# A change to a kernel

A Trainium2 kernel in raw Bass. Each change is traced through the code before it is run; then its result is given, and at the end why.

## The inputs

From the reference program:

~~~python
kernel_name = 'mk_metaformer_d4_conv_nchw384_r4_38385e'
~~~

The reference program's inputs, by name, type and shape:

~~~text
x: float32 [16, 96, 16, 16]
L0_conv_w_large: float32 [96, 1, 13, 13]
L0_conv_w_small: float32 [96, 1, 3, 3]
L0_conv_g_l: float32 [96]
L0_conv_b_l: float32 [96]
L0_conv_m_l: float32 [96]
L0_conv_v_l: float32 [96]
L0_conv_g_s: float32 [96]
L0_conv_b_s: float32 [96]
L0_conv_m_s: float32 [96]
L0_conv_v_s: float32 [96]
L0_conv_g_i: float32 [96]
L0_conv_b_i: float32 [96]
L0_conv_m_i: float32 [96]
L0_conv_v_i: float32 [96]
L0_ffn_gate_w: float32 [96, 4]
L0_ffn_gate_b: float32 [4]
L0_ffn_w1: float32 [4, 96, 384]
L0_ffn_b1: float32 [4, 384]
L0_ffn_w2: float32 [4, 384, 96]
L0_ffn_b2: float32 [4, 96]
L1_conv_Wq: float32 [96, 24]
L1_conv_q_scale: float32 [96]
L1_conv_q_bias: float32 [96]
L1_conv_Wk: float32 [96, 96]
L1_conv_k_scale: float32 [96]
L1_conv_k_bias: float32 [96]
L1_conv_Wv: float32 [192, 96]
L1_conv_v_scale: float32 [192]
L1_conv_v_bias: float32 [192]
L1_conv_Wp: float32 [24, 192]
L1_conv_p_scale: float32 [24]
L1_conv_p_bias: float32 [24]
L1_conv_Wo: float32 [96, 24]
L1_conv_o_scale: float32 [96]
L1_conv_o_bias: float32 [96]
L1_ffn_gate_w: float32 [96, 4]
L1_ffn_gate_b: float32 [4]
L1_ffn_w1: float32 [4, 96, 384]
L1_ffn_b1: float32 [4, 384]
L1_ffn_w2: float32 [4, 384, 96]
L1_ffn_b2: float32 [4, 96]
L2_conv_w_v: float32 [96, 1, 3, 3]
L2_conv_b_v: float32 [96]
L2_conv_w_q: float32 [96, 1, 3, 3]
L2_conv_b_q: float32 [96]
L2_conv_w_k: float32 [96, 1, 3, 3]
L2_conv_b_k: float32 [96]
L2_conv_w_off1: float32 [96, 1, 3, 3]
L2_conv_b_off1: float32 [96]
L2_conv_ln_g: float32 [96]
L2_conv_ln_b: float32 [96]
L2_conv_w_off2: float32 [2, 96]
L2_conv_w_out: float32 [96, 96]
L2_ffn_gate_w: float32 [96, 4]
L2_ffn_gate_b: float32 [4]
L2_ffn_w1: float32 [4, 96, 384]
L2_ffn_b1: float32 [4, 384]
L2_ffn_w2: float32 [4, 384, 96]
L2_ffn_b2: float32 [4, 96]
L3_conv_wq_dw: float32 [96, 1, 3, 3]
L3_conv_wq_bn_g: float32 [96]
L3_conv_wq_bn_b: float32 [96]
L3_conv_wq_bn_m: float32 [96]
L3_conv_wq_bn_v: float32 [96]
L3_conv_wq_pw: float32 [128, 96]
L3_conv_wkv_dw: float32 [96, 1, 3, 3]
L3_conv_wkv_bn_g: float32 [96]
L3_conv_wkv_bn_b: float32 [96]
L3_conv_wkv_bn_m: float32 [96]
L3_conv_wkv_bn_v: float32 [96]
L3_conv_wkv_pw: float32 [256, 96]
L3_conv_wo: float32 [96, 128]
L3_conv_bo: float32 [96]
L3_ffn_W1: float32 [384, 96]
L3_ffn_b1: float32 [384]
L3_ffn_W2: float32 [96, 384]
L3_ffn_b2: float32 [96]
~~~

## The kernel

This version passes the check below. Parts that the changes do not touch are left out, as marked.

~~~python
from contextlib import ExitStack
import numpy as np
# ... lines 3 to 8 stand in the diff
P = 128
C = 96
CB = C + 1
NI = 16
SIDE = 16
PIX = SIDE * SIDE
NT = NI * PIX // P
HALF = C // 2
KL, KS = 13, 3
GC = P // SIDE
NG = C // GC
NE, HID = 4, 4 * C
KC = HID // P
GT = 4
GW = GT * P
HEADS, KD, DH = 6, 16, 32
DS = C // 4
BN_EPS = 1e-5
def wait(eng, sem, count):
    if isinstance(count, int) and count <= 0:
        return
    eng.wait_ge(sem, count)
class Chain:
    def __init__(self, eng, sem, start=0):
        self.eng, self.sem, self.start, self.n = eng, sem, start, 0
    def sync(self, ins):
        ins.then_inc(self.sem, 1)
        self.n += 1
        self.eng.wait_ge(self.sem, self.start + self.n)
def layernorm_stats(dve, chain, tiles, stats, mean, var, eps, rows=P):
    n = len(tiles)
    for j, tile in enumerate(tiles):
        last = dve.bn_stats(stats[0:rows, j, :], tile)
    chain.sync(last)
    s = stats[0:rows, 0:n, :]
    dve.tensor_tensor(mean[0:rows, 0:n], s[:, :, 1], s[:, :, 4], ALU.subtract)
    chain.sync(dve.tensor_tensor(var[0:rows, 0:n], s[:, :, 2], s[:, :, 5], ALU.add))
    dve.scalar_tensor_tensor(out=mean[0:rows, 0:n], in0=mean[0:rows, 0:n], scalar=0.25,
                             in1=mean[0:rows, 0:n], op0=ALU.mult, op1=ALU.mult)
    chain.sync(dve.tensor_scalar(var[0:rows, 0:n], var[0:rows, 0:n], 1.0 / C, eps, ALU.mult, ALU.add))
    chain.sync(dve.tensor_tensor(var[0:rows, 0:n], var[0:rows, 0:n], mean[0:rows, 0:n], ALU.add))
def layernorm_apply(dve, chain, tiles, outs, stats, mean, rstd, rows=P):
    n = len(tiles)
    s = stats[0:rows, 0:n, :]
    chain.sync(dve.tensor_tensor(mean[0:rows, 0:n], s[:, :, 1], s[:, :, 4], ALU.add))
    chain.sync(dve.tensor_scalar(mean[0:rows, 0:n], mean[0:rows, 0:n], 0.5, None, ALU.mult))
    for j, (tile, out) in enumerate(zip(tiles, outs)):
        last = dve.tensor_scalar(out, tile, mean[0:rows, j:j + 1], rstd[0:rows, j:j + 1],
                                 ALU.subtract, ALU.mult)
    return last
# ... lines 59 to 66 stand in the diff
        return self.nc.alloc_semaphore(name=f"{self.tag}_{name}")
def l0_conv(nc, T, A):
    with ExitStack() as ctx:
        s = Scope(nc, ctx, "l0c")
        x0 = s.sb("x0", [P, NT, C])
        xn = s.sb("xn", [P, 2, C, SIDE])
        xt = s.sb("xt", [P, NG, NI, SIDE])
        band = s.sb("band", [P, NG, KL, SIDE])
        band_s = s.sb("band_s", [P, NG, KS, SIDE])
        full = s.sb("full", [P, NG * KL, GC, SIDE])
        bn = s.sb("bn", [P, 4, 3, NG])
        inv = s.sb("inv", [P, 3, NG])
        shift = s.sb("shift", [P, 3, NG])
        eye = s.sb("eye", [P, SIDE])
        eyes = s.sb("eyes", [P, NG, SIDE])
        own = s.sb("own", [P, GC])
        mhalf = s.sb("mhalf", [P, 3 * NG])
        stats = s.sb("stats", [P, NT, 6])
        mean = s.sb("mean", [P, NT])
        var = s.sb("var", [P, NT])
        rstd = s.sb("rstd", [P, NT])
        conv = s.sb("conv", [P, 2, PIX])
        back = s.sb("back", [P, 2, SIDE, C])
        backB = s.sb("backB", [P, NT, C])
        tp = [s.psum(f"tp{i}", [P, 512]) for i in range(2)]
        cp = [s.psum(f"cp{i}", [P, 512]) for i in range(2)]
        bp = [s.psum(f"bp{i}", [P, 512]) for i in range(2)]
        x0_in, w_in, res_in, ident_in = (s.sem(n) for n in ("x0_in", "w_in", "res_in", "ident_in"))
        mhalf_set, v_eps, bn_pow, ln_var, ln_rstd = (s.sem(n) for n in
            ("mhalf_set", "v_eps", "bn_pow", "ln_var", "ln_rstd"))
        dve_step, band_done, full_act, full_dve, xn_done = (s.sem(n) for n in
            ("dve_step", "band_done", "full_act", "full_dve", "xn_done"))
        turned, xt_done, conv_done, conv_out, back_done, back_out = (s.sem(n) for n in
            ("turned", "xt_done", "conv_done", "conv_out", "back_done", "back_out"))
        stored, reread = s.sem("stored"), s.sem("reread")
        block = ctx.enter_context(nc.Block())
        @block.sync
        def _(sp):
# ... lines 105 to 107 left out
            for n, (w1, w2, gw, b2) in enumerate(T["moe"]):
                sp.dma_start(w1[:, :, :], A[f"w1_{n}"]).then_inc(T["moe_in"][n], 16)
                sp.dma_start(w2[:, :, :], A[f"w2_{n}"]).then_inc(T["moe_in"][n], 16)
                sp.dma_start(gw[:, :], A[f"gw_{n}"]).then_inc(T["moe_in"][n], 16)
                sp.dma_start(b2[:, :, :], A[f"b2_{n}"]).then_inc(T["moe_in"][n], 16)
# ... lines 113 to 128 left out
        def _(act):
# ... lines 130 to 135 left out
            for k in range(0, GC, 2):
                act.activation(full[:, :, k, :], band[:, :, :, :].rearrange("p g r x -> p (g r) x"), ACT.Copy,
                               scale=own[:, k:k + 1]).then_inc(full_act, 1)
            for g2 in range(NG // 2):
                act.wait_ge(turned, g2 + 1)
                act.activation(xt[:, 2 * g2:2 * g2 + 2, :, :].rearrange("p g i r -> p (g i r)"), tp[g2 % 2][:, :],
                               ACT.Copy).then_inc(xt_done, 1)
# ... lines 143 to 149 left out
        def _(dve):
            chain = Chain(dve, dve_step)
            dve.wait_ge(w_in, 80)
            chain.sync(dve.tensor_scalar(shift[:, :, :], bn[:, 3, :, :], BN_EPS, None, ALU.add))
# ... lines 154 to 156 left out
            layernorm_stats(dve, chain, tiles, stats, mean, var, 1e-6)
# ... lines 158 to 161 left out
            chain.sync(dve.tensor_tensor(shift[:, :, :], bn[:, 1, :, :], shift[:, :, :], ALU.subtract))
            chain.sync(dve.tensor_tensor(shift[:, 0, :], shift[:, 0, :], shift[:, 1, :], ALU.add))
            chain.sync(dve.tensor_tensor(shift[:, 0, :], shift[:, 0, :], shift[:, 2, :], ALU.add))
# ... lines 165 to 172 left out
            chain.sync(dve.tensor_tensor(inner, inner, sv, ALU.add))
            chain.sync(dve.tensor_tensor(band[:, :, KL // 2, :], band[:, :, KL // 2, :], eyes[:, :, :], ALU.add))
            dve.sem_inc(band_done, 1)
            dve.wait_ge(ln_rstd, 1)
            layernorm_apply(dve, chain, tiles, [xn[:, t // SIDE, :, t % SIDE] for t in range(NT)],
                            stats, mean, rstd).then_inc(xn_done, 1)
# ... lines 179 to 189 left out
            dve.tensor_tensor(T["X"][:, :, :], T["X"][:, :, :], backB[:, :, :], ALU.add)
        @block.tensor
        def _(pe):
            ident = T["ident"]
            pe.wait_ge(ident_in, 16)
            pe.wait_ge(xn_done, 1)
            for g2 in range(NG // 2):
                if g2 >= 2:
                    pe.wait_ge(xt_done, g2 - 1)
                for k in range(4):
                    g, h = 2 * g2 + k // 2, k % 2
                    last = pe.transpose(tp[g2 % 2][:, k * P:(k + 1) * P], xn[:, h, GC * g:GC * (g + 1), :]
                                        .rearrange("p c x -> p (c x)"), ident[:, :])
                last.then_inc(turned, 1)
            pe.wait_ge(full_act, GC // 2)
            pe.wait_ge(full_dve, 1)
            def conv_group(g):
                pe.wait_ge(xt_done, g // 2 + 1)
# ... lines 208 to 210 left out
                order = [KL // 2] + [r for r in range(KL) if r != KL // 2]
                for n, r in enumerate(order):
                    d = r - KL // 2
                    lo, hi = max(0, -d), min(SIDE, SIDE - d)
                    last = pe.matmul(out[:, :, lo:hi], full[:, g * KL + r, :, :].rearrange("p c x -> p (c x)"),
                                     xt[:, g, :, lo + d:hi + d], start=(n == 0), stop=(n == KL - 1))
                last.then_inc(conv_done, 1)
            def turn_back(g):
                pe.wait_ge(conv_out, g + 1)
                if g >= 2:
                    pe.wait_ge(back_out, g - 1)
                for h in range(2):
                    last = pe.transpose(bp[g % 2][:, h * P:(h + 1) * P], conv[:, g % 2, h * P:(h + 1) * P],
                                        ident[:, :])
                last.then_inc(back_done, 1)
            conv_group(0)
            for g in range(NG):
                if g + 1 < NG:
                    conv_group(g + 1)
                turn_back(g)
def moe(nc, T, A, layer):
    w1, w2, gw, b2 = T["moe"][layer]
    X, ident = T["X"], T["ident"]
    STEPS = NT // GT
# ... lines 235 to 242 stand in the diff
        var = s.sb("var", [P, GT])
        rstd = s.sb("rstd", [P, GT])
        mhalf = s.sb("mhalf", [P, GT])
        euler = s.sb("euler", [P, GT * NE])
        smax = s.sb("smax", [P, GT])
        logit = s.sb("logit", [P, GT, NE])
# ... lines 249 to 264 stand in the diff
            pool.memset(euler[:, :], float(np.e)).then_inc(consts, 1)
            pool.wait_ge(consts, 1)
            def rstd_of(g):
                pool.wait_ge(var_done, g + 1)
                pool.tensor_tensor(rstd[:, :], var[:, :], mhalf[:, :], ALU.pow).then_inc(rstd_done, 1)
            def exp_of(g):
                pool.wait_ge(logit_done, g + 1)
                pool.tensor_tensor(prob[:, :, :], euler[:, :].rearrange("p (t e) -> p t e", e=NE),
                                   logit[:, :, :], ALU.pow).then_inc(exp_done, 1)
            with pool.Fori(0, STEPS) as g:
                rstd_of(g)
# ... lines 276 to 319 stand in the diff
                    last = dve.tensor_tensor(rank[:, :, d:NE], rank[:, :, d:NE], ahead, ALU.add)
# ... lines 321 to 373 stand in the diff
                for k in range(KC):
                    n = e * KC + k
                    if k == 0:
# ... lines 377 to 420 stand in the diff
                        n = e * KC + k
# ... lines 422 to 447 stand in the diff
    with ExitStack() as ctx:
        s = Scope(nc, ctx, "l1c")
        wq = s.sb("wq", [CB, 2, P])
        wk = s.sb("wk", [CB, 2, P])
        qk_sb = s.sb("qk_sb", [P, 2, 2, 2])
        wv = s.sb("wv", [CB, H * DH])
        sv = s.sb("sv", [C, H * DH])
        wp = s.sb("wp", [C, 2, DS])
        sp_ = s.sb("sp", [DS, 2])
        wo = s.sb("wo", [DS, C])
        wx = s.sb("wx", [CB, C])
        so = s.sb("so", [C, C])
        xn = s.sb("xn", [P, 2, 2, C])
        xi = s.sb("xi", [CB, 2, PIX])
        qs = s.sb("qs", [P, 2, 2, PIX])
        ks = s.sb("ks", [P, 2, 2, PIX])
        vs = s.sb("vs", [P, 2, 2, H * DH])
        prob = s.sb("prob", [P, 2, 2, PIX])
        pt = s.sb("pt", [P, 2, 2, PIX])
        nmax = s.sb("nmax", [P, 2, 2])
        sums = s.sb("sums", [P, 2, H, 2])
        rinv = s.sb("rinv", [P, 2, H])
        ro = s.sb("ro", [P, 2, H * DH])
        rt = s.sb("rt", [C, 2, PIX])
        u = s.sb("u", [DS, PIX])
        stats = s.sb("stats", [P, 2, 6])
# ... lines 474 to 482 left out
        names = ("w_in", "consts", "w_ready", "var_done", "rstd_done", "dve_step", "xn_done", "scored", "maxed",
                 "exped", "turned", "pt_done", "valued", "ro_done", "m1_in", "m2_in", "m1_out", "m2_out")
        (w_in, consts, w_ready, var_done, rstd_done, dve_step, xn_done, scored, maxed,
         exped, turned, pt_done, valued, ro_done, m1_in, m2_in, m1_out, m2_out) = (s.sem(n) for n in names)
        block = ctx.enter_context(nc.Block())
# ... lines 488 to 490 left out
        def images(eng, body):
# ... lines 492 to 494 left out
            with eng.Fori(1, NB // 2 - 1) as i:
# ... lines 496 to 498 left out
        def tokens_n(b):
            return 3 * b + 1 if isinstance(b, int) and b <= 1 else 4 * b
        def tail_n(b):
            return 4 * NB if isinstance(b, int) and b == NB - 1 else 4 * b + 7
        def keys_n(b):
            return b + 1 if isinstance(b, int) and b <= 1 else 3 * b - 1
        def wp_n(b):
            return 3 * NB - 1 if isinstance(b, int) and b == NB - 1 else 3 * b + 3
        @block.sync
        def _(sp):
            for t, name in loads:
                sp.dma_start(t[tuple(slice(None) for _ in t.shape)], A[name]).then_inc(w_in, 16)
        @block.gpsimd
        def _(pool):
            pool.memset(mhalf[:, :], -0.5).then_inc(consts, 1)
            pool.wait_ge(consts, 1)
            with pool.Fori(0, NB) as b:
                pool.wait_ge(var_done, b + 1)
                pool.tensor_tensor(rstd[:, :], var[:, :], mhalf[:, :], ALU.pow).then_inc(rstd_done, 1)
        @block.vector
        def _(dve):
            PREP, TAIL = 6, 4
            def ln(b, p, start):
                chain = Chain(dve, dve_step, start)
                tiles = [X[:, 2 * b + t, :] for t in range(2)]
                layernorm_stats(dve, chain, tiles, stats, mean, var, 1e-6)
                dve.sem_inc(var_done, 1)
                wait(dve, rstd_done, b + 1)
                layernorm_apply(dve, chain, tiles, [xn[:, p, t, :] for t in range(2)], stats, mean, rstd
                                ).then_inc(xn_done, 1)
                assert chain.n == PREP
            def row_max(b, h):
# ... lines 531 to 533 left out
                dve.tensor_reduce(nmax[:, h % 2, :], sc_ps[h % 2][:, :].rearrange("p (t m) -> p t m", t=2),
                                  AX.X, ALU.max, negate=True).then_inc(maxed, 1)
            def turned_out(b, h):
                n = H * b + h
                wait(dve, turned, n + 1)
                wait(dve, valued, n - 1)
                dve.tensor_copy(pt[:, h % 2, :, :].rearrange("p m n -> p (m n)"), tr_ps[h % 2][:, :]
                                ).then_inc(pt_done, 1)
            def norm_heads(b, p, start):
                chain = Chain(dve, dve_step, start)
# ... lines 544 to 552 left out
            def wp_out(b):
                wait(dve, m2_in, wp_n(b))
                dve.tensor_scalar(u[:, :], m2[0:DS, 0:PIX], sp_[:, 0:1], sp_[:, 1:2], ALU.mult, ALU.add
                                  ).then_inc(m2_out, 1)
            def wo_out(b):
                wait(dve, m2_in, wp_n(b) + 1)
                for t in range(2):
                    x = X[:, 2 * b + t, :]
                    last = dve.scalar_tensor_tensor(out=x, in0=m2[:, t * C:(t + 1) * C], scalar=0.0, in1=x,
                                                    op0=ALU.max, op1=ALU.add)
                last.then_inc(m2_out, 1)
            def tokens_out(b, p):
                wait(dve, m1_in, tokens_n(b))
                if not isinstance(b, int) or b >= 2:
                    wait(dve, m2_in, wp_n(b - 2) + 1)
                dve.tensor_scalar(xi[0:C, p, :], m1[0:C, 0:PIX], 1.0, None, ALU.mult).then_inc(m1_out, 1)
            def keys_out(b, p):
                wait(dve, m2_in, keys_n(b))
                wait(dve, scored, H * (b - 1))
                dve.tensor_scalar(ks[:, p, 0, :], m2[:, 0:PIX], qk_sb[:, 0, 1, 0:1], qk_sb[:, 1, 1, 0:1],
                                  ALU.mult, ALU.add)
                dve.tensor_scalar(ks[0:2 * DH, p, 1, :], m2[0:2 * DH, PIX:2 * PIX], qk_sb[0:2 * DH, 0, 1, 1:2],
                                  qk_sb[0:2 * DH, 1, 1, 1:2], ALU.mult, ALU.add).then_inc(m2_out, 1)
            def at(b, part):
                if part == "heads":
                    return PREP + PREP + (b - 1) * (PREP + 1)
                return PREP + b * (PREP + 1) if isinstance(b, int) and b == 0 else PREP + PREP + (b - 1) * (
                    PREP + 1) + 1
            def body(b, p, first, last):
                row_max(b, 1)
                turned_out(b, 0)
                if not first:
                    norm_heads(b - 1, 1 - p, at(b, "heads"))
                row_max(b, 2)
                if not last:
                    ln(b + 1, 1 - p, at(b, "ln"))
                turned_out(b, 1)
                row_max(b, 3)
                turned_out(b, 2)
                if not first:
                    wp_out(b - 1)
                row_max(b, 4)
                turned_out(b, 3)
                if not last:
                    tokens_out(b + 1, 1 - p)
                if not first:
                    wo_out(b - 1)
                row_max(b, 5)
                turned_out(b, 4)
# ... lines 602 to 604 left out
                turned_out(b, 5)
            dve.memset(xi[C:CB, :, :], 1.0)
# ... lines 607 to 619 left out
        def _(act):
            def exps(b, p, h):
                n = H * b + h
                act.wait_ge(maxed, n + 1)
                wait(act, turned, n - 1)
                if h == 0:
                    wait(act, ro_done, b - 1)
                for t in range(2):
                    act.activation(prob[:, h % 2, t, :], sc_ps[h % 2][:, t * PIX:(t + 1) * PIX], ACT.Exp,
                                   bias=nmax[:, h % 2, t:t + 1], accum_out=sums[:, p, h, t:t + 1]).then_inc(exped, 1)
            def heads_out(b):
                wait(act, m1_in, tail_n(b))
                wait(act, m2_in, wp_n(b - 1))
                act.activation(rt[:, :, :].rearrange("p a n -> p (a n)"), m1[0:C, :], ACT.Copy).then_inc(m1_out, 1)
# ... lines 634 to 640 left out
            def values_out(b, p):
                wait(act, m1_in, tokens_n(b) + 2)
                wait(act, valued, H * (b - 1))
                act.activation(vs[:, p, :, :].rearrange("p t c -> p (t c)"), m1[:, 0:2 * H * DH], ACT.Copy
                               ).then_inc(m1_out, 1)
            def body(b, p, first, last):
                exps(b, p, 1)
                if not first:
# ... lines 649 to 665 left out
        def _(pe):
# ... lines 667 to 677 left out
            def turn(b, h):
                n = H * b + h
                pe.wait_ge(exped, 2 * (n + 1))
                wait(pe, pt_done, n - 1)
                for t in range(2):
                    for m in range(2):
                        last = pe.transpose(tr_ps[h % 2][:, m * PIX + t * P:m * PIX + (t + 1) * P],
                                            prob[:, h % 2, t, m * P:(m + 1) * P], ident[:, :])
                last.then_inc(turned, 1)
# ... lines 687 to 719 left out
            def turn_tokens(b, p):
                wait(pe, xn_done, b + 1)
# ... lines 722 to 741 left out
            def body(b, p, first, last):
                scores(b, p, 1)
                turn(b, 0)
                if not first:
                    values(b - 1, 1 - p, H - 1)
                scores(b, p, 2)
                turn(b, 1)
                values(b, p, 0)
                if not first:
                    turn_heads(b - 1)
                scores(b, p, 3)
                turn(b, 2)
                values(b, p, 1)
                if not first:
                    mix_heads(b - 1)
                scores(b, p, 4)
                turn(b, 3)
                if not first:
# ... lines 760 to 764 left out
                turn(b, 4)
# ... lines 766 to 772 left out
                turn(b, 5)
# ... lines 774 to 789 left out
QP = PIX // 4
KP = KPIX // 4
HG = P // HC2
# ... lines 793 to 796 left out
def l2_sample(nc, T, A, R):
    X, ident = T["X"], T["ident"]
    Q, K, V = R["Q"], R["K"], R["V"]
    TAPS = KS * KS
    with ExitStack() as ctx:
        s = Scope(nc, ctx, "l2s")
# ... lines 803 to 813 left out
        on = s.sb("on", [P, C])
# ... lines 815 to 821 left out
        stats = s.sb("stats", [P, 2, 6])
# ... lines 823 to 830 left out
        tp, qp, kp, op, fp, gp, vp, sp_ = (s.psum(n, [P, 512]) for n in
                                           ("tp", "qp", "kp", "op", "fp", "gp", "vp", "sp"))
        names = ("w_in", "consts", "diag_done", "var_done", "rstd_done", "ovar_done", "orstd_done", "dve_step",
                 "xn_done", "turned", "xp_done", "q_in", "q_out", "k_in", "k_out", "off_in", "off_out",
                 "on_in", "on_done", "og_in", "og_out", "pos_in", "pos_out", "th_done", "dist_done", "hat_done",
                 "bil_done", "val_done", "vt_in", "vt_out", "smp_in", "smp_out")
        S = {n: s.sem(n) for n in names}
        block = ctx.enter_context(nc.Block())
# ... lines 839 to 841 left out
        def _(sp):
            for t, name in loads:
                sp.dma_start(t[tuple(slice(None) for _ in t.shape)], A[name]).then_inc(S["w_in"], 16)
        @block.gpsimd
        def _(pool):
# ... lines 847 to 849 left out
            pool.memset(mhalf[:, :], -0.5).then_inc(S["consts"], 1)
            pool.wait_ge(S["consts"], 1)
            def tokens_rstd(b):
                wait(pool, S["var_done"], b + 1)
                pool.tensor_tensor(rstd[:, :], var[:, :], mhalf[:, :], ALU.pow).then_inc(S["rstd_done"], 1)
# ... lines 855 to 859 left out
            with pool.Fori(0, NI - 1) as b:
# ... lines 861 to 863 left out
        STATS, APPLY, TAPS_A, TAPS_B = 4, 2, 5, 3
        EACH = TAPS_A + STATS + TAPS_B + APPLY
        def images(eng, body):
# ... lines 867 to 869 left out
            with eng.Fori(1, NI // 2 - 1) as i:
# ... lines 871 to 874 left out
        def _(dve):
            def ln_stats(b, chain):
                layernorm_stats(dve, chain, [X[:, 2 * b + t, :] for t in range(2)], stats, mean, var, 1e-6)
                dve.sem_inc(S["var_done"], 1)
            def ln_apply(b, chain):
                wait(dve, S["rstd_done"], b + 1)
                wait(dve, S["turned"], b)
                layernorm_apply(dve, chain, [X[:, 2 * b + t, :] for t in range(2)], [xn[:, t, :] for t in range(2)],
                                stats, mean, rstd).then_inc(S["xn_done"], 1)
# ... lines 884 to 889 left out
            def body(b, p, last):
                chain = Chain(dve, S["dve_step"], STATS + APPLY + b * (STATS + APPLY + EACH))
                if not (isinstance(b, int) and b == 0):
# ... lines 893 to 896 left out
                for t in range(TAPS):
                    image = xp[:, p, t // KS:t // KS + SIDE, t % KS:t % KS + SIDE]
                    if t == 0:
                        ins = dve.tensor_scalar(v3, image, taps[:, 3, 0:1], bias[:, 3:4], ALU.mult, ALU.add)
                    else:
                        ins = dve.scalar_tensor_tensor(out=v3, in0=image, scalar=taps[:, 3, t:t + 1], in1=v3,
                                                       op0=ALU.mult, op1=ALU.add)
# ... lines 904 to 921 left out
                dve.tensor_tensor(pos[:, :, :], gp[:, 0:2 * KPIX].rearrange("p (a n) -> p a n", a=2), ref[:, :, :],
                                  ALU.add).then_inc(S["pos_out"], 1)
                assert chain.n == EACH + (0 if last else STATS + APPLY) - 0, chain.n
            dve.wait_ge(S["w_in"], 16 * len(loads))
            dve.wait_ge(S["consts"], 1)
            chain = Chain(dve, S["dve_step"])
# ... lines 928 to 936 left out
        def _(act):
            def tokens_out(b, p):
                wait(act, S["turned"], b + 1)
                wait(act, S["k_in"], b - 1)
                wait(act, S["val_done"], b - 1)
                act.activation(xp[:, p, 1:SIDE + 1, 1:SIDE + 1],
                               tp[0:C, 0:PIX].rearrange("c (y x) -> c y x", x=SIDE), ACT.Copy
                               ).then_inc(S["xp_done"], 1)
            def sampled_out(b):
                wait(act, S["smp_in"], b + 1)
                act.activation(V[:, b, :], sp_[0:C, 0:KPIX], ACT.Copy).then_inc(S["smp_out"], 1)
            def body(b, p, last):
# ... lines 949 to 957 left out
                if not (isinstance(b, int) and b == 0):
# ... lines 959 to 976 left out
            act.wait_ge(S["consts"], 1)
# ... lines 978 to 981 left out
        def _(pe):
            def turn(b):
                wait(pe, S["xn_done"], b + 1)
                wait(pe, S["xp_done"], b)
                for t in range(2):
                    ins = pe.transpose(tp[0:C, t * P:(t + 1) * P], xn[:, t, :], ident[:, :])
                ins.then_inc(S["turned"], 1)
# ... lines 989 to 1003 left out
            def body(b, p, last):
# ... lines 1005 to 1013 left out
                if not (isinstance(b, int) and b == 0):
                    sample(b - 1)
                if not last:
                    turn(b + 1)
# ... lines 1018 to 1026 left out
                for k in range(2):
                    ins = pe.matmul(gp[:, k * KPIX:(k + 1) * KPIX], woff[:, k, :], og[:, :], start=True, stop=True)
                ins.then_inc(S["pos_in"], 1)
            pe.wait_ge(S["w_in"], 16 * len(loads))
            turn(0)
# ... lines 1032 to 1034 left out
def l2_mix(nc, T, A, R):
    X, ident = T["X"], T["ident"]
    Q, K, V = R["Q"], R["K"], R["V"]
    with ExitStack() as ctx:
        s = Scope(nc, ctx, "l2m")
# ... lines 1040 to 1049 left out
        at = s.sb("at", [HG * KP, 2, N3 * QP])
# ... lines 1051 to 1056 left out
        S = {n: s.sem(n) for n in names}
        block = ctx.enter_context(nc.Block())
# ... lines 1059 to 1073 left out
        def _(dve):
# ... lines 1075 to 1097 left out
            with dve.Fori(1, NI // 2) as i:
# ... lines 1099 to 1104 left out
            for n in range(NT // GT):
                dve.wait_ge(S["y_in"], n + 1)
                x = X[:, GT * n:GT * (n + 1), :].rearrange("p t c -> p (t c)")
                dve.tensor_tensor(x, yp[n % 2][:, 0:GT * C], x, ALU.add).then_inc(S["y_out"], 1)
        @block.scalar
        def _(act):
            for g, j in PARTS[6:]:
                ins = act.activation(rows(qr, g, j, QP), chans(Q, g, j, QP), ACT.Copy)
            ins.then_inc(S["moved_act"], 1)
            def body(b, p):
                wait(act, S["at_in"], b + 1)
                wait(act, S["o_in"], b - 1)
                act.activation(at[:, p, :], ap_[p][0:HG * KP, 0:N3 * QP], ACT.Copy).then_inc(S["at_out"], 1)
                wait(act, S["o_in"], b + 1)
                act.activation(orow[:, b, :, :], op[p][:, 0:N3 * QP].rearrange("p (g m) -> p g m", g=N3), ACT.Copy
# ... lines 1120 to 1179 left out
QG = 5
GI = NI // QG
TG = GI * PIX // P
QB, Q_EPS = 128.0, 1e-5
def l3_conv(nc, T, A):
    X, ident = T["X"], T["ident"]
    TAPS = KS * KS
    VW = INNER + INNER + C
    with ExitStack() as ctx:
# ... lines 1189 to 1215 left out
        stats = s.sb("stats", [P, 2, 6])
# ... lines 1217 to 1220 left out
        tp, qp, cp, kv0, kv1, pp, zp, yp = (s.psum(n, [P, 512]) for n in
# ... lines 1222 to 1226 left out
        S = {n: s.sem(n) for n in names}
# ... lines 1228 to 1239 left out
        def _(sp):
            for t, name in loads:
                sp.dma_start(t[tuple(slice(None) for _ in t.shape)], A[name]).then_inc(S["w_in"], 16)
        @block.gpsimd
        def _(pool):
            pool.memset(xp[:, :, :, :], 0.0)
            pool.memset(ones[:, :], 1.0)
            pool.memset(mhalf[:, :], -0.5).then_inc(S["consts"], 1)
            pool.wait_ge(S["consts"], 1)
            pool.wait_ge(S["v_eps"], 1)
            pool.tensor_tensor(inv[:, :], shift[:, :], mhalf[0:C, :], ALU.pow).then_inc(S["bn_pow"], 1)
            with pool.Fori(0, NI) as b:
                pool.wait_ge(S["var_done"], b + 1)
                pool.tensor_tensor(rstd[:, :], var[:, :], mhalf[:, :], ALU.pow).then_inc(S["rstd_done"], 1)
        STATS, APPLY = 4, 2
        EACH = TAPS + 2
        @block.vector
        def _(dve):
            def ln_stats(b, chain):
                layernorm_stats(dve, chain, [X[:, 2 * b + t, :] for t in range(2)], stats, mean, var, 1e-6)
                dve.sem_inc(S["var_done"], 1)
            def ln_apply(b, chain):
                wait(dve, S["rstd_done"], b + 1)
                wait(dve, S["turned"], b)
                layernorm_apply(dve, chain, [X[:, 2 * b + t, :] for t in range(2)], [xn[:, t, :] for t in range(2)],
                                stats, mean, rstd).then_inc(S["xn_done"], 1)
            def output(b):
                wait(dve, S["y_in"], b + 1)
                x = X[:, bass.ds(2 * b, 2), :].rearrange("p t c -> p (t c)")
                dve.tensor_tensor(x, yp[:, 0:2 * C], x, ALU.add).then_inc(S["y_out"], 1)
            def body(b, p, last):
# ... lines 1271 to 1308 left out
                dve.tensor_tensor(z[:, :, :].rearrange("p t c -> p (t c)"), pp[:, INNER:3 * INNER],
                                  prod[:, :, :].rearrange("p t c -> p (t c)"), ALU.subtract).then_inc(S["z_out"], 1)
# ... lines 1311 to 1328 left out
            base = chain.n
# ... lines 1330 to 1343 left out
        def _(act):
            def tokens_out(b, p):
                wait(act, S["turned"], b + 1)
# ... lines 1347 to 1351 left out
            def body(b, p, last):
# ... lines 1353 to 1355 left out
                act.activation(q[:, :], tp[:, 0:PIX], ACT.Copy).then_inc(S["q_out"], 1)
# ... lines 1357 to 1372 left out
        def _(pe):
            def turn(b):
                wait(pe, S["xn_done"], b + 1)
                wait(pe, S["q_out"], b)
                for t in range(2):
                    ins = pe.transpose(tp[0:C, t * P:(t + 1) * P], xn[:, t, :], ident[:, :])
                ins.then_inc(S["turned"], 1)
            def body(b, p, last):
# ... lines 1381 to 1391 left out
                pe.matmul(tp[:, 0:PIX], wq[:, :], yq[:, :], start=True, stop=True).then_inc(S["q_in"], 1)
# ... lines 1393 to 1434 left out
            pe.wait_ge(S["consts"], 1)
            pe.matmul(pp[:, 0:1], ones[:, :], dtot[:, :], start=True, stop=True).then_inc(S["m0_in"], 1)
def l3_ffn(nc, T, A, out):
    X, ident = T["X"], T["ident"]
    R1, R2 = HID // QG, C // QG
    TOKS = TG * P
    with ExitStack() as ctx:
        s = Scope(nc, ctx, "l3f")
        w1 = s.sb("w1", [CB, HID])
        w2 = s.sb("w2", [P, KC, C])
        b2 = s.sb("b2", [P, C])
# ... lines 1446 to 1450 left out
        xt = s.sb("xt", [CB, TOKS])
# ... lines 1452 to 1457 left out
        stats = s.sb("stats", [P, TG, 6])
# ... lines 1459 to 1462 left out
        tp = [s.psum(f"tp{i}", [P, 512]) for i in range(2)]
        up = [s.psum(f"up{i}", [P, 512]) for i in range(4)]
        mp = s.psum("mp", [P, 512])
        gp = s.psum("gp", [P, 512])
# ... lines 1467 to 1469 left out
        S = {n: s.sem(n) for n in names}
# ... lines 1471 to 1475 left out
        def _(sp):
            for t, name in loads:
                sp.dma_start(t[tuple(slice(None) for _ in t.shape)], A[name]).then_inc(S["w_in"], 16)
# ... lines 1479 to 1484 left out
        def _(pool):
            pool.memset(ones[:, :], 1.0)
            pool.memset(mhalf[:, :], -0.5).then_inc(S["consts"], 1)
            pool.wait_ge(S["consts"], 1)
            with pool.Fori(0, QG) as g:
                pool.wait_ge(S["var_done"], g + 1)
                pool.tensor_tensor(rstd[:, :], var[:, :], mhalf[:, :], ALU.pow).then_inc(S["rstd_done"], 1)
        @block.vector
        def _(dve):
            LN, QUANT = 6, 14
            def ln(g, chain):
                tiles = [X[:, TG * g + j, :] for j in range(TG)]
                layernorm_stats(dve, chain, tiles, stats, mean, var, 1e-5)
                dve.sem_inc(S["var_done"], 1)
                wait(dve, S["rstd_done"], g + 1)
                wait(dve, S["turned"], g)
                layernorm_apply(dve, chain, tiles, [xn[:, j, :] for j in range(TG)], stats, mean, rstd
                                ).then_inc(S["xn_done"], 1)
# ... lines 1503 to 1555 left out
            for k in range(KC):
                part = w2[:, k, 0:QG * R2].rearrange("p (g r) -> p g r", g=QG)
# ... lines 1558 to 1564 left out
            for k in range(KC):
                part = w2[:, k, 0:QG * R2].rearrange("p (g r) -> p g r", g=QG)
# ... lines 1567 to 1579 left out
            base = chain.n
# ... lines 1581 to 1585 left out
        def _(act):
            act.wait_ge(S["centred"], 1)
            act.activation(sg[0:C, 0, :], w1[0:C, :], ACT.Sign).then_inc(S["signs"], 1)
            act.activation(sg[:, 1, 0:KC * C], w2[:, :, :].rearrange("p k c -> p (k c)"), ACT.Sign
                           ).then_inc(S["signs"], 1)
            def body(g, last):
                wait(act, S["turned"], g + 1)
                wait(act, S["up_in"], 2 * KC * g)
                act.activation(xt[0:C, 0:512], tp[0][0:C, :], ACT.Copy)
                act.activation(xt[0:C, 512:TOKS], tp[1][0:C, 0:TB], ACT.Copy).then_inc(S["xt_done"], 1)
                wait(act, S["down_in"], g)
                for m in range(2 * KC):
                    wait(act, S["up_max"], 2 * KC * g + m + 1)
                    k, lo, n = m // 2, 512 * (m % 2), (512, TB)[m % 2]
                    act.activation(hid[:, k, lo:lo + n], up[m % 4][:, 0:n], ACT.Copy).then_inc(S["up_out"], 1)
                for k in range(KC):
                    wait(act, S["clipped"], KC * g + k + 1)
                    act.activation(hid[:, k, :], hid[:, k, :], ACT.Gelu).then_inc(S["hid_done"], 1)
# ... lines 1604 to 1608 left out
        def _(pe):
            def top_of(g, k):
# ... lines 1611 to 1613 left out
                pe.matmul(gp[:, 0:1], ones[0:1, :], top[:, k:k + 1], start=True, stop=True).then_inc(S["top_in"], 1)
            def body(g, last):
                wait(pe, S["xn_done"], g + 1)
# ... lines 1617 to 1619 left out
                ins.then_inc(S["turned"], 1)
                wait(pe, S["xt_done"], g + 1)
# ... lines 1622 to 1627 left out
                wait(pe, S["hid_done"], KC * (g + 1))
# ... lines 1629 to 1635 left out
            pe.wait_ge(S["consts"], 1)
# ... lines 1637 to 1644 left out
def build(nc, A, out, phases=PHASES, load_x=False):
    with ExitStack() as ctx:
        s = Scope(nc, ctx, "all")
        T = {"X": s.sb("X", [P, NT, C]), "ident": s.sb("ident", [P, P])}
# ... lines 1649 to 1651 left out
        T["moe_in"] = [s.sem(f"moe_in{n}") for n in range(3)]
        if load_x:
            ld = s.sem("ld")
            with nc.Block() as block:
                @block.sync
                def _(sp):
                    sp.dma_start(T["ident"][:, :], A["ident"]).then_inc(ld, 16)
                    sp.dma_start(T["X"][:, :, :], A["x_tokens"]).then_inc(ld, 16)
                    for n, (w1, w2, gw, b2) in enumerate(T["moe"]):
                        sp.dma_start(w1[:, :, :], A[f"w1_{n}"]).then_inc(T["moe_in"][n], 16)
                        sp.dma_start(w2[:, :, :], A[f"w2_{n}"]).then_inc(T["moe_in"][n], 16)
                        sp.dma_start(gw[:, :], A[f"gw_{n}"]).then_inc(T["moe_in"][n], 16)
                        sp.dma_start(b2[:, :, :], A[f"b2_{n}"]).then_inc(T["moe_in"][n], 16)
# ... lines 1665 to 1667 left out
        for ph in phases:
            before = nc.snapshot_sems()
# ... lines 1670 to 1681 left out
            nc.clear_and_free_semaphores(nc.allocated_since(before))
            nc.all_engine_barrier()
        if "l3f" not in phases:
            st = s.sem("st")
# ... lines 1686 to 1694 left out
def layouts(v):
# ... lines 1696 to 1718 left out
    for n in range(3):
        g = lambda name: v[f"L{n}_ffn_{name}"]
        w1 = np.concatenate([np.transpose(g("w1"), (1, 0, 2)).reshape(C, NE * HID), g("b1").reshape(1, -1)])
# ... lines 1722 to 1759 left out
    px, py = np.arange(P) % SIDE, np.arange(P) // SIDE
# ... lines 1761 to 1785 left out
~~~

## The check

Each version is built for the chip and then run in the instruction-level simulator with its race detector on. The run must end, and the outputs must be finite and agree with the reference within bounds. A version can fail by a data race, a semaphore race, a deadlock, NaN or inf, wrong values, a read of memory that it has not written, or a refusal by the build. The simulator fills memory that was never written with NaN and refuses most reads of bytes that still belong to an earlier tile.

## Change 1, to the kernel above

~~~diff
--- before.py
+++ after.py
@@ -3,6 +3,7 @@
 import concourse.bass as bass
 from concourse import mybir
 F32 = mybir.dt.float32
+F32R = mybir.dt.float32r
 ALU = mybir.AluOpType
 ACT = mybir.ActivationFunctionType
 AX = mybir.AxisListType
@@ -59,8 +60,8 @@
 class Scope:
     def __init__(self, nc, ctx, tag):
         self.nc, self.ctx, self.tag = nc, ctx, tag
-    def sb(self, name, shape):
-        return self.ctx.enter_context(self.nc.sbuf_tensor(f"{self.tag}_{name}", shape, F32))
+    def sb(self, name, shape, dtype=F32):
+        return self.ctx.enter_context(self.nc.sbuf_tensor(f"{self.tag}_{name}", shape, dtype))
     def psum(self, name, shape):
         return self.ctx.enter_context(self.nc.psum_tensor(f"{self.tag}_{name}", shape, F32))
     def sem(self, name):
@@ -235,8 +236,12 @@
     UPS = 4
     with ExitStack() as ctx:
         s = Scope(nc, ctx, f"moe{layer}")
+        w1h = s.sb("w1h", [CB, NE * KC, P], F32R)
+        w1l = s.sb("w1l", [CB, NE * KC, P], F32R)
         xn = s.sb("xn", [P, GT, C])
-        xt = s.sb("xt", [CB, GW])
+        xt = s.sb("xt", [CB, 2, GW])
+        xh = s.sb("xh", [CB, 2, GW], F32R)
+        xl = s.sb("xl", [CB, 2, GW], F32R)
         hid = s.sb("hid", [P, NE * KC, GW])
         stats = s.sb("stats", [P, GT, 6])
         mean = s.sb("mean", [P, GT])
@@ -249,16 +254,25 @@
         prob = s.sb("prob", [P, GT, NE])
         ge = s.sb("ge", [P, 3, GT, NE])
         rank = s.sb("rank", [P, GT, NE])
-        gate = s.sb("gate", [P, GT, NE])
+        gate = s.sb("gate", [P, 2, GT, NE])
         up = [s.psum(f"up{i}", [P, 512]) for i in range(UPS)]
         tp = s.psum("tp", [P, 512])
         gp = s.psum("gp", [P, 512])
         dn = [s.psum(f"dn{i}", [P, 512]) for i in range(2)]
         names = ("consts", "var_done", "rstd_done", "logit_done", "exp_done", "dve_step", "xn_done", "turned",
-                 "xt_done", "gates_in", "gates_read", "up_done", "hid_done", "down_done", "added")
-        (consts, var_done, rstd_done, logit_done, exp_done, dve_step, xn_done, turned,
-         xt_done, gates_in, gates_read, up_done, hid_done, down_done, added) = (s.sem(n) for n in names)
+                 "xt_done", "xl_done", "w_high", "w_low", "gates_in", "gates_read", "up_done", "hid_done",
+                 "down_done", "added")
+        (consts, var_done, rstd_done, logit_done, exp_done, dve_step, xn_done, turned, xt_done, xl_done, w_high,
+         w_low, gates_in, gates_read, up_done, hid_done, down_done, added) = (s.sem(n) for n in names)
         block = ctx.enter_context(nc.Block())
+        def steps(eng, step):
+            step(0, 0, False)
+            with eng.Fori(1, STEPS // 2) as i:
+                step(2 * i - 1, 1, False)
+                step(2 * i, 0, False)
+            step(STEPS - 1, 1, True)
+        def expert(t, e):
+            return t[:, e * KC:(e + 1) * KC, :]
         @block.gpsimd
         def _(pool):
             pool.memset(mhalf[:, :], -0.5)
@@ -276,44 +290,37 @@
                 exp_of(g)
         @block.vector
         def _(dve):
-            dve.memset(xt[C:CB, :], 1.0)
-            STATS, APPLY, GATES, SUM = 4, 2, 15, 2 * NE - 1
-            def before(g, part):
-                prep = STATS + APPLY + GATES
-                n = prep + g * (SUM + 1 + prep)
-                at = {"sum": 0, "e0": NE, "stats": NE + 1, "e1": NE + 1 + STATS,
-                      "apply": NE + 2 + STATS, "e2": NE + 2 + STATS + APPLY, "e3": NE + 3 + STATS + APPLY,
-                      "gates": NE + 4 + STATS + APPLY}
-                return n + at[part]
-            def stats_of(g, start):
-                chain = Chain(dve, dve_step, start)
+            STATS, APPLY, GATES = 4, 2, 15
+            EACH = STATS + APPLY + GATES + 2 * NE
+            def stats_of(g, chain):
                 layernorm_stats(dve, chain, [X[:, GT * g + j, :] for j in range(GT)], stats, mean, var, 1e-5)
                 dve.sem_inc(var_done, 1)
-                assert chain.n == STATS, chain.n
-            def apply_of(g, start):
-                chain = Chain(dve, dve_step, start)
+            def apply_of(g, chain):
                 wait(dve, rstd_done, g + 1)
                 wait(dve, turned, g)
                 layernorm_apply(dve, chain, [X[:, GT * g + j, :] for j in range(GT)],
                                 [xn[:, j, :] for j in range(GT)], stats, mean, rstd).then_inc(xn_done, 1)
-                assert chain.n == APPLY
-            def gates_of(g, start):
-                chain = Chain(dve, dve_step, start)
+            def low_of(g, p):
+                wait(dve, xt_done, g + 1)
+                dve.tensor_tensor(xl[0:C, p, :], xt[0:C, p, :], xh[0:C, p, :].bitcast(F32), ALU.subtract
+                                  ).then_inc(xl_done, 1)
+            def gates_of(g, p, chain):
                 wide = lambda a: a.unsqueeze(2).broadcast_to([P, GT, NE])
                 scores = gp[:, 0:GT * NE].rearrange("p (t e) -> p t e", e=NE)
-                dve.wait_ge(gates_in, g + 1)
+                wait(dve, gates_in, g + 1)
                 chain.sync(dve.tensor_reduce(smax[:, :], scores, AX.X, ALU.max))
                 chain.sync(dve.tensor_tensor(logit[:, :, :], scores, wide(smax[:, :]), ALU.subtract))
                 dve.sem_inc(logit_done, 1)
                 dve.sem_inc(gates_read, 1)
-                dve.wait_ge(exp_done, g + 1)
+                for e in range(NE):
+                    dve.memset(rank[:, :, e], float(NE - 1 - e))
+                wait(dve, exp_done, g + 1)
                 chain.sync(dve.tensor_reduce(smax[:, :], prob[:, :, :], AX.X, ALU.add))
                 chain.sync(dve.reciprocal(smax[:, :], smax[:, :]))
                 chain.sync(dve.tensor_tensor(prob[:, :, :], prob[:, :, :], wide(smax[:, :]), ALU.mult))
                 for d in range(1, NE):
-                    dve.tensor_tensor(ge[:, d - 1, :, 0:NE - d], prob[:, :, 0:NE - d], prob[:, :, d:NE], ALU.is_ge)
-                for e in range(NE):
-                    last = dve.memset(rank[:, :, e], float(NE - 1 - e))
+                    last = dve.tensor_tensor(ge[:, d - 1, :, 0:NE - d], prob[:, :, 0:NE - d], prob[:, :, d:NE],
+                                             ALU.is_ge)
                 chain.sync(last)
                 for d in range(1, NE):
                     ahead = ge[:, d - 1, :, 0:NE - d]
@@ -321,53 +328,60 @@
                     if d < NE / 2:
                         chain.sync(last)
                     chain.sync(dve.tensor_tensor(rank[:, :, 0:NE - d], rank[:, :, 0:NE - d], ahead, ALU.subtract))
+                best = gate[:, p, :, :]
                 chain.sync(dve.scalar_tensor_tensor(
-                    out=gate[:, :, :].rearrange("p t e -> p (t e)"), in0=rank[:, :, :].rearrange("p t e -> p (t e)"),
+                    out=best.rearrange("p t e -> p (t e)"), in0=rank[:, :, :].rearrange("p t e -> p (t e)"),
                     scalar=2.0, in1=prob[:, :, :].rearrange("p t e -> p (t e)"), op0=ALU.is_lt, op1=ALU.mult))
-                chain.sync(dve.tensor_reduce(smax[:, :], gate[:, :, :], AX.X, ALU.add))
+                chain.sync(dve.tensor_reduce(smax[:, :], best, AX.X, ALU.add))
                 chain.sync(dve.tensor_scalar(smax[:, :], smax[:, :], 1e-9, None, ALU.add))
                 chain.sync(dve.reciprocal(smax[:, :], smax[:, :]))
-                chain.sync(dve.tensor_tensor(gate[:, :, :], gate[:, :, :], wide(smax[:, :]), ALU.mult))
-                assert chain.n == GATES, chain.n
-            def bias_sums(g, start):
-                chain = Chain(dve, dve_step, start)
+                chain.sync(dve.tensor_tensor(best, best, wide(smax[:, :]), ALU.mult))
+            def bias_sums(g, p, chain):
                 for e in range(NE):
                     for j in range(GT):
                         x = X[:, GT * g + j, :]
-                        last = dve.scalar_tensor_tensor(out=x, in0=b2[:, e, :], scalar=gate[:, j, e:e + 1], in1=x,
+                        last = dve.scalar_tensor_tensor(out=x, in0=b2[:, e, :], scalar=gate[:, p, j, e:e + 1], in1=x,
                                                         op0=ALU.mult, op1=ALU.add)
                     chain.sync(last)
-            def expert_sum(g, e, start):
-                chain = Chain(dve, dve_step, start)
-                dve.wait_ge(down_done, NE * g + e + 1)
+            def expert_sum(g, p, e, chain):
+                wait(dve, down_done, NE * g + e + 1)
                 for j in range(GT):
                     x = X[:, GT * g + j, :]
                     last = dve.scalar_tensor_tensor(out=x, in0=dn[e % 2][:, j * C:(j + 1) * C],
-                                                    scalar=gate[:, j, e:e + 1], in1=x, op0=ALU.mult, op1=ALU.add)
+                                                    scalar=gate[:, p, j, e:e + 1], in1=x, op0=ALU.mult, op1=ALU.add)
                 chain.sync(last)
                 dve.sem_inc(added, 1)
-            def step(g, last):
-                bias_sums(g, before(g, "sum"))
-                expert_sum(g, 0, before(g, "e0"))
-                n = -STATS if last else 0
-                m = -STATS - APPLY if last else 0
-                if not last:
-                    stats_of(g + 1, before(g, "stats"))
-                expert_sum(g, 1, before(g, "e1") + n)
-                if not last:
-                    apply_of(g + 1, before(g, "apply"))
-                expert_sum(g, 2, before(g, "e2") + m)
-                expert_sum(g, 3, before(g, "e3") + m)
-                if not last:
-                    gates_of(g + 1, before(g, "gates"))
+            def step(g, p, last):
+                chain = Chain(dve, dve_step, base + g * EACH)
+                bias_sums(g, p, chain)
+                if not last:
+                    stats_of(g + 1, chain)
+                expert_sum(g, p, 0, chain)
+                if not last:
+                    apply_of(g + 1, chain)
+                expert_sum(g, p, 1, chain)
+                if not last:
+                    low_of(g + 1, 1 - p)
+                    gates_of(g + 1, 1 - p, chain)
+                expert_sum(g, p, 2, chain)
+                expert_sum(g, p, 3, chain)
+                assert chain.n == (2 * NE if last else EACH), chain.n
+            dve.memset(xt[C:CB, :, :], 1.0)
+            chain = Chain(dve, dve_step)
+            stats_of(0, chain)
             dve.wait_ge(consts, 1)
-            stats_of(0, 0)
-            apply_of(0, STATS)
-            dve.wait_ge(T["moe_in"][layer], 64)
-            gates_of(0, STATS + APPLY)
-            with dve.Fori(0, STEPS - 1) as g:
-                step(g, False)
-            step(STEPS - 1, True)
+            dve.tensor_copy(xh[C:CB, :, :], xt[C:CB, :, :])
+            dve.tensor_tensor(xl[C:CB, :, :], xt[C:CB, :, :], xt[C:CB, :, :], ALU.subtract)
+            apply_of(0, chain)
+            for e in range(NE):
+                dve.wait_ge(w_high, e + 1)
+                dve.tensor_tensor(expert(w1l, e), expert(w1, e), expert(w1h, e).bitcast(F32), ALU.subtract
+                                  ).then_inc(w_low, 1)
+                if e == 0:
+                    low_of(0, 0)
+            gates_of(0, 0, chain)
+            base = chain.n
+            steps(dve, step)
         @block.scalar
         def _(act):
             def gelus(g, e):
@@ -377,44 +391,52 @@
                         wait(act, down_done, NE * (g - 1) + e + 1)
                     wait(act, up_done, NE * KC * g + n + 1)
                     act.activation(hid[:, n, :], up[n % UPS][:, :], ACT.Gelu).then_inc(hid_done, 1)
-            def turned_out(g):
-                act.wait_ge(turned, g + 1)
-                wait(act, up_done, NE * KC * g)
-                act.activation(xt[0:C, :], tp[0:C, :], ACT.Copy).then_inc(xt_done, 1)
-            turned_out(0)
+            def turned_out(g, p):
+                wait(act, turned, g + 1)
+                act.activation(xh[0:C, p, :], tp[0:C, :], ACT.Copy)
+                act.activation(xt[0:C, p, :], tp[0:C, :], ACT.Copy).then_inc(xt_done, 1)
+            act.wait_ge(T["moe_in"][layer], 64)
+            act.activation(expert(w1h, 0), expert(w1, 0), ACT.Copy).then_inc(w_high, 1)
+            turned_out(0, 0)
+            for e in range(1, NE):
+                act.activation(expert(w1h, e), expert(w1, e), ACT.Copy).then_inc(w_high, 1)
             gelus(0, 0)
-            def step(g, last, first=False):
-                for e in range(1, NE):
-                    gelus(g, e)
-                if not last:
-                    turned_out(g + 1)
+            def step(g, p, last):
+                gelus(g, 1)
+                gelus(g, 2)
+                if not last:
+                    turned_out(g + 1, 1 - p)
+                gelus(g, 3)
+                if not last:
                     gelus(g + 1, 0)
-            step(0, False)
-            with act.Fori(1, STEPS - 1) as g:
-                step(g, False)
-            step(STEPS - 1, True)
+            steps(act, step)
         @block.tensor
         def _(pe):
             def turn(g):
-                pe.wait_ge(xn_done, g + 1)
+                wait(pe, xn_done, g + 1)
                 wait(pe, xt_done, g)
                 for j in range(GT):
                     last = pe.transpose(tp[0:C, j * P:(j + 1) * P], xn[:, j, :], ident[:, :])
                 last.then_inc(turned, 1)
-            def gates(g):
-                pe.wait_ge(xt_done, g + 1)
+            def gates(g, p):
+                wait(pe, xt_done, g + 1)
                 wait(pe, gates_read, g)
                 for j in range(GT):
-                    last = pe.matmul(gp[:, j * NE:(j + 1) * NE], xt[:, j * P:(j + 1) * P], gw[:, :],
+                    last = pe.matmul(gp[:, j * NE:(j + 1) * NE], xt[:, p, j * P:(j + 1) * P], gw[:, :],
                                      start=True, stop=True)
                 last.then_inc(gates_in, 1)
-            def ups(g, e):
+            def ups(g, p, e):
+                if e == 0:
+                    wait(pe, xl_done, g + 1)
                 for k in range(KC):
                     n = e * KC + k
                     wait(pe, hid_done, NE * KC * g + n - UPS + 1)
-                    pe.matmul(up[n % UPS][:, :], w1[:, n, :], xt[:, :], start=True, stop=True).then_inc(up_done, 1)
+                    bank = up[n % UPS][:, :]
+                    pe.matmul(bank, w1h[:, n, :], xh[:, p, :], start=True, stop=False)
+                    pe.matmul(bank, w1l[:, n, :], xh[:, p, :], start=False, stop=False)
+                    pe.matmul(bank, w1h[:, n, :], xl[:, p, :], start=False, stop=True).then_inc(up_done, 1)
             def downs(g, e):
-                pe.wait_ge(hid_done, NE * KC * g + (e + 1) * KC)
+                wait(pe, hid_done, NE * KC * g + (e + 1) * KC)
                 wait(pe, added, NE * g + e - 1)
                 for j in range(GT):
                     for k in range(KC):
@@ -422,26 +444,25 @@
                         last = pe.matmul(dn[e % 2][:, j * C:(j + 1) * C], hid[:, n, j * P:(j + 1) * P], w2[:, n, :],
                                          start=(k == 0), stop=(k == KC - 1))
                 last.then_inc(down_done, 1)
-            def step(g, last):
+            def step(g, p, last):
                 for e in range(1, NE):
-                    ups(g, e)
-                    if e < NE - 1:
-                        downs(g, e - 1)
-                if not last:
-                    turn(g + 1)
-                downs(g, NE - 2)
-                if not last:
-                    gates(g + 1)
-                    ups(g + 1, 0)
+                    if isinstance(g, int) and g == 0:
+                        wait(pe, w_low, e + 1)
+                    ups(g, p, e)
+                    if e == NE - 1 and not last:
+                        gates(g + 1, 1 - p)
+                    downs(g, e - 1)
+                    if e == NE - 2 and not last:
+                        turn(g + 1)
+                if not last:
+                    ups(g + 1, 1 - p, 0)
                 downs(g, NE - 1)
             pe.wait_ge(T["moe_in"][layer], 64)
             turn(0)
-            gates(0)
-            ups(0, 0)
-            step(0, False)
-            with pe.Fori(1, STEPS - 1) as g:
-                step(g, False)
-            step(STEPS - 1, True)
+            gates(0, 0)
+            pe.wait_ge(w_low, 1)
+            ups(0, 0, 0)
+            steps(pe, step)
 def l1_attention(nc, T, A):
     X, ident = T["X"], T["ident"]
     H, NB = HEADS, NI
~~~

### Trace

1. The diff, hunk by hunk.
 - `F32R` is named, and `Scope.sb` takes a dtype.
 - New SBUF: `w1h`, `w1l` `[97, 12, 128]`; `xt` doubles to `[97, 2, 512]`; `xh`, `xl` have that shape in F32R; `gate` doubles.
 - New semaphores: `xl_done`, `w_high`, `w_low`. A `steps` helper peels step 0 and step 7 and pairs the rest.
 - DVE: new `low_of`, weight residues, earlier `rank` memsets, a new order in `step`, one chain per step.
 - ACT: rounds weights, copies `tp` twice, and moves `turned_out` before `gelus(g, 3)`.
 - PE: three matmuls per `up` bank; `turn`, `gates` and `downs` are reordered.

2. Trip count and parity. `STEPS` = 32/4 = 8. `Fori(1, 4)` gives i = 1, 2, 3, so the steps are 0; 1, 2; 3, 4; 5, 6; 7. Parities are 0; 1, 0 in each pair; 1. Each step's p is g mod 2, and `1 - p` is right for g+1. All three engines use the helper; the pool still runs g = 0..7.

3. Chain counts. `layernorm_stats` syncs 4 times and `layernorm_apply` 2. `gates_of`: 2 before the exp wait, 3 for the normalised prob, 1 for `ge`, then d=1 twice, d=2 once, d=3 once, then 5, which is 15. `EACH` = 4+2+15+8 = 29. A step has 4 bias sums, 4 stats, 1, 2, 1, 15, 1, 1 = 29; the last has 8. `base` = 21, since the w1l subtractions and `low_of` do not use the chain. Step 1 starts at 50, step 7 at 224. The counts agree with the assert.

4. Operand legality. `w1h`, `w1l`, `xh`, `xl` are SBUF; the matmul output is 128 by 512 fp32, one bank. Both matmul operands are F32R in all three products, and every write to them goes through an F32R output: ACT Copy, `tensor_copy`, or `tensor_tensor`. The bitcasts are 4 bytes to 4 bytes, read only. Two-input DVE operations start both inputs at partition 0, or both at 96, so they share a quadrant, as the Trainium skill's VectorE page asks. The skill does not say how F32R rounds on write; some risk stays there. Added space is about 12,288 bytes of weights and 10 KiB of xt, xh and xl per partition, far from the limit.

5. First writes of row 96. Is `xh[C:CB]` written before PE reads it? DVE does `dve.memset(xt[C:CB, :, :], 1.0)`, then `stats_of(0, chain)` with four completion waits on later DVE instructions, then `tensor_copy` into `xh[C:CB]` and the subtraction into `xl[C:CB]`. Both slots are covered. PE `ups(g, p, 0)` waits `xl_done` g+1, incremented by a later DVE instruction on a FIFO queue. For the xt row, `gates(0, 0)` waits `xt_done` 1, which follows `turned`, `xn_done` and so the memset. It closes.

6. Weight arrival. DVE no longer waits `moe_in`. Is `w1` or `b2` read too early? ACT does `act.wait_ge(T["moe_in"][layer], 64)` before the first `w_high`; 64 is the full count of four DMAs. DVE waits `w_high` e+1 before reading `w1`, and `bias_sums` follows these, so b2 is ordered too. PE has its own `moe_in` wait for gw and w2. PE reads `w1l` of expert 0 after `w_low` 1 and of expert e after `w_low` e+1 in step 0, which also covers `w1h` through `w_high`. Later steps need no wait.

7. Reuse of `xt`/`xh`. In step g ACT writes slot 1-p for g+1. Old readers are `gates(g-1)`, `low_of(g-1)` and all `ups(g-1, ...)`. ACT has just passed `gelus(g, 2)`, whose wait is `up_done` 12g+9, so PE has finished every ups of g-1, and those waited on `xl_done` g from `low_of(g-1)`. `gates(g-1)` is issued before `ups(g-1, ·, 0)`, and matmuls complete in program order. ACT writes xh before xt, and the increment hangs on the xt copy, so `xt_done` covers both.

8. Reuse of `xl`. `low_of(g+1, 1-p)` runs after `expert_sum(g, p, 1)`, which waited `down_done` 4g+2. That comes after all ups of g-1 on PE. For g = 1, writing slot 0 for step 2, `down_done` 6 is waited for, and PE by then has finished all step 0 ups. It closes. `tp` is rewritten by `turn(g+1)` after `xt_done` g+1, past both reads.

9. PSUM accumulation and banks. `start=True` on the first product only, then two with `start=False`; the three are adjacent, and no other group uses that bank. Bank n%4: n=0 of step g+1 waits `hid_done` 12g+9, meaning gelu of index 8, the previous user of bank 0, is done. n=4 of step 0 waits 1. The up-bank evacuation wait comes before the first product. `dn[e%2]`: `downs(g, e)` waits `added` 4g+e-1, which is the end of the sum two experts back. `gp` is rewritten after `gates_read` g+1.

10. Startup order. Is there a cycle? DVE applies 0; PE turns; ACT, after expert 0's `w_high`, copies and raises `xt_done` to 1. DVE makes `w1l` expert 0, then `low_of(0, 0)`. ACT's `w_high` 2..4 depend on nothing further. PE `gates(0, 0)`, then `w_low` 1, `xl_done` 1, three ups without a hid wait. DVE finishes the residues and `gates_of(0)` needs `gates_in` 1, already issued. No cycle.

11. A middle step, g=3. PE: ups e=1, downs 0 (`hid_done` 39, raised by the preceding `gelus(3, 0)`; `added` 11), ups 2, downs 1, turn(4). turn(4) needs `xn_done` 5: DVE `apply_of(4)` after `expert_sum(3, 0)`, whose `down_done` 13 is already issued. ACT passes `gelus(3, 2)` and then waits `turned` 5; PE issues it before ups 3. ups 3 needs `hid_done` up to 44; ACT reached 45 before the copy. `gates(4)` needs `xt_done` 5 and `gates_read` 4: available. `downs(3, 2)` needs `added` 13. `ups(4, 0)` needs `xl_done` 5, which DVE raises after `expert_sum(3, 1)` on `down_done` 14, issued earlier, and `hid_done` 45..47 from `gelus(3, 3)`. `downs(3, 3)` needs 48 and `added` 14. ACT `gelus(4, 0)` waits `down_done` 13. DVE `gates_of(4)` needs `gates_in` 5, issued before `downs(3, 2)`. Every wait points to something issued earlier.

12. Last step 7. PE skips turn, gates and next ups; ACT runs gelus 1, 2, 3; DVE runs the sums. `downs(7, 3)` needs `hid_done` 96 = 8*12. Nothing is left waiting.

13. DVE internals. The `rank` memsets now follow the gates' second sync and precede `exp_done`; previous rank reads were synced. The first rank add follows the `ge` sync, which completes later than the memsets. `gate[:, 1-p]` is filled while sums 2 and 3 of g still read `gate[:, p]`: that is why it is doubled, and the halves are disjoint. `stats_of(g+1)` touches X tiles of g+1 only; `var` is rewritten after `rstd_done` g+1 was seen. The pool overwrites `prob` only after `logit_done` g+2, issued when `gates_of(g)` has ended.

14. Values. w·x is taken as wh·xh + wl·xh + wh·xl, dropping only the product of the two residues. The bias row has residue 0 in `xl` and 1.0 in `xh`, so both bias parts are added once. Routing keeps fp32 `xt` and `gw`.

15. Weighing. No race, count error or cycle was found. The riskiest new access is ACT overwriting `xh` slot 1-p while PE may still stream it; `gelus(g, 2)` waiting on `up_done` 12g+9 closes it. What stays open is F32R rounding and its acceptance by the builder. A pass is forecast.

Verdict before the run: it passes the check (chance of passing: 83 in 100).

### Result

The version passed the check.

## Why change 1 passed

A near version failed with a data race:

~~~text
RaceCondition: Serialization hazard (Pool instruction with Q7 core 6 writing SBUF partitions 96-111 then Pool instruction with Q7 core 0 writing SBUF partitions 96-111): the earlier instruction is Pool instruction #9 and engine Pool is only synchronized with Pool instructions through #8 when the current instruction issues; two Q7 cores both reading, or both writing, the same 16 SBUF partitions at the same time can corrupt data and hang the Pool engine (seen on trn2 hardware). Make the Pool engine wait for the earlier instruction's completion before it issues the current one.
Earlier instruction:
[cut]
~~~

From that version to this one:

~~~diff
--- before.py
+++ after.py
@@ -277,5 +277,4 @@
         def _(pool):
             pool.memset(mhalf[:, :], -0.5)
-            pool.memset(xt[C:CB, :, :], 1.0)
             pool.memset(euler[:, :], float(np.e)).then_inc(consts, 1)
             pool.wait_ge(consts, 1)
@@ -368,4 +367,5 @@
                 expert_sum(g, p, 3, chain)
                 assert chain.n == (2 * NE if last else EACH), chain.n
+            dve.memset(xt[C:CB, :, :], 1.0)
             chain = Chain(dve, dve_step)
             stats_of(0, chain)
~~~

The place most easily broken is the row of ones at partition `C` = 96. This version writes it on the vector engine: `dve.memset(xt[C:CB, :, :], 1.0)`. It comes before `stats_of(0, chain)`, whose waits are all met before `xh[C:CB]` and `xl[C:CB]` are made from it. `gates` reads it only after `xt_done`, which follows `turned` and `xn_done`.

The near version put that memset on Pool, between the `mhalf` and `euler` memsets, with no wait between them. The settled rule, which the message applies, counts Q7 cores from the operand's start partition. In `mhalf[:, :]`, starting at 0, core 6 has partitions 96-111. In `xt[C:CB, :, :]`, starting at 96, core 0 has them. Two cores could therefore write the same 16 partitions at once. The message states that this can corrupt data and hang the Pool engine, as seen on trn2 hardware. Its instruction text is cut, but the order "core 6 … then … core 0" makes `mhalf` then `xt` the likely pair.

With the memset on the vector engine, Pool's two opening memsets both start at partition 0, so each core keeps its own partitions and no wait between them is needed. The kernel before the change also wrote this row with `dve.memset`. A run on a chip: not run.

The trace in hindsight. The forecast was right. Step 5 came nearest: it placed the row-96 memset on DVE and ordered its readers. No step asked which engine may write a start-96 operand beside Pool's full-height memsets, so the near version's fault was not considered.

Step 9: "no other group uses that bank" is false, since 12 groups a step share 4 banks; its own `hid_done` wait protects the reuse. Step 11: "`hid_done` 45..47 from `gelus(3, 3)`" is false for 45, which `gelus(3, 2)` raises; `gelus(3, 3)` raises 46 to 48. The wait is still met.

The pass settles, for this check, the F32R doubt of steps 4 and 15.

To carry over. When a memset or other compute write whose operand starts above partition 0 is placed on Pool, check the neighbouring Pool instructions for operands with another start partition that cover the same 16 partitions; without a completion wait between them, two Q7 cores can write there at once.
